# A change to a kernel

A Trainium2 kernel in raw Bass. Each change is traced through the code before it is run; then its result is given, and at the end why.

## The inputs

From the reference program:

~~~python
kernel_name = 'mk_flamingo_gated_d1_seqx_r4_973ce6'
~~~

The reference program's inputs, by name, type and shape:

~~~text
x: float32 [32, 256, 256]
ctx_1024: float32 [32, 256, 256]
g_xattn: float32 [1]
g_ffn: float32 [1]
L0_xattn_Wq: float32 [256, 256]
L0_xattn_bq: float32 [256]
L0_xattn_Wk: float32 [256, 256]
L0_xattn_bk: float32 [256]
L0_xattn_Wv: float32 [256, 256]
L0_xattn_bv: float32 [256]
L0_xattn_Wo: float32 [256, 256]
L0_xattn_bo: float32 [256]
L0_ffn_kernel: bfloat16 [256, 256]
L0_ffn_input_scale: float32 [1]
L0_ffn_kernel_scale: float32 [1]
L0_ffn_bias: bfloat16 [256]
~~~

## The kernel

This version passes the check below. Parts that the changes do not touch are left out, as marked.

~~~python
from contextlib import ExitStack
import concourse.bass as bass
from concourse import mybir
ALU = mybir.AluOpType
ACT = mybir.ActivationFunctionType
AX = mybir.AxisListType
BF16 = mybir.dt.bfloat16
F32 = mybir.dt.float32
I32 = mybir.dt.int32
P = 128
NB = 32
TOK = 256
E = 256
D = 16
NJ = E // D
EC = E // P
TT = TOK // P
TOPK = 64
GH = 8
GT = 2 * GH
RING = 4
OPS = 3
MASKS = 4
PARTS = 3
SPLITS = 96
EPS = 1e-5
BIG = 3.0e38
DROP = 2.0 ** 100
Q_LEVELS = (0, 0, 1, 1, 0, 2)
K_LEVELS = (0, 1, 0, 1, 2, 0)
ROUNDS = TOPK // 8
GUIDES = 3
AIM = 60.5
WINDOW = 8
# ... lines 35 to 47 stand in the diff
JUNK = 4
THIRDS = ((0, 1, 2, 3, 4), (5, 6, 7, 8, 9), (10, 11, 12, 13, 14, 15))
def at(count):
    return max(count, 0) if isinstance(count, int) else count
def head_of(g, n):
    return 4 * (n % 4) + 2 * g + n // 4
def earlier(b, p, u, g, n, lag, before):
    if n >= lag:
        return b, p, u, g, n - lag
    if before:
        return (b, p, u, 0, n + GH - lag) if g else (b - 1, 1 - p, (u - 1) % OPS, 1, n + GH - lag)
    return None
def build(nc, x, ctx_in, g_x, g_f, Wq, bq, Wk, bk, Wv, bv, Wo, bo, fk, s_in, s_k, fb, out):
    with ExitStack() as stack:
        def sb(name, shape, dt=F32):
            return stack.enter_context(nc.sbuf_tensor(name, shape, dt))
        def ps(name, shape, dt=F32):
            return stack.enter_context(nc.psum_tensor(name, shape, dt))
        def sem(name):
            return stack.enter_context(nc.semaphore(name))
        x_in = sb("x_in", [P, TT, E])
        ctx_sb = sb("ctx_sb", [P, TT, E])
        xn_sb = x_in
        xT = sb("xT", [P, EC, TOK])
        cT = sb("cT", [P, EC, TOK])
        proj = [sb(f"proj{k}", [P, EC, TOK]) for k in range(3)]
        split = [sb(f"split{k}", [P, 3, EC, TOK], BF16) for k in range(2)]
        rest = sb("rest", [P, EC, TOK])
        rows = sb("rows", [SPLITS, NJ, TOK], BF16)
        qs = [sb(f"qs{u}", [SPLITS + PARTS, NJ, NJ, D], BF16) for u in range(OPS)]
        ks = [sb(f"ks{u}", [SPLITS + PARTS, NJ, NJ, D], BF16) for u in range(OPS)]
        v_aug = [sb(f"v_aug{p}", [P, 2 * NJ, 2 * D]) for p in range(2)]
        score_sb = sb("score_sb", [P, RING, GT, TOK])
        mx = sb("mx", [P, RING, GT])
        top = sb("top", [P, 2 * GT])
        topT = sb("topT", [P, 2 * GT])
        top_rest = sb("top_rest", [P, 2 * GT])
# ... lines 85 to 105 stand in the diff
        final_count = sb("final_count", [P, GT])
        following = sb("following", [P, GT, 1 + WINDOW])
        ranks = sb("ranks", [P, WINDOW])
        place = sb("place", [P, GT, WINDOW])
        pick = sb("pick", [P, GT, WINDOW])
        pick65 = sb("pick65", [P, GT, WINDOW])
        s64 = sb("s64", [P, GT])
        s65 = sb("s65", [P, GT])
        unsure_b = sb("unsure_b", [P, GT])
        unsure_f = sb("unsure_f", [1, GT + 1])
        unsure_i = sb("unsure_i", [1, 1], I32)
        numbers = sb("numbers", [1, GT])
        marked = sb("marked", [1, GT + 1])
        listed = sb("listed", [1, GT])
        listed_i = sb("listed_i", [1, GT + 1], I32)
        gauss_sq = place[:].bitcast(BF16)
        gauss_mean = sb("gauss_mean", [P, GT])
        variance = sb("variance", [P, GT])
        spread = [sb(f"spread{k}", [P, GT]) for k in range(2)]
# ... lines 125 to 145 left out
        yabs_sb = masked[:, 2:2 + TT, :]
# ... lines 147 to 149 left out
        fbias_sb = masked[:, 2, :].bitcast(BF16).rearrange("p (t e) -> p t e", e=E)
        w_raw = score_sb[:, RING - 1, 0:EC, :]
# ... lines 152 to 186 left out
        s_id = sem("constants_ready")
        s_tanh = sem("tanh_done")
        s_init = sem("setup_steps")
        s_kq = sem("kernel_quantised")
        s_x = sem("x_loaded")
        s_ctx = sem("ctx_loaded")
        s_mv = [sem(f"moments_ready{k}") for k in range(2)]
        s_bn = [sem(f"halves_ready{k}") for k in range(2)]
        s_ln = [sem(f"layernorm_steps{k}") for k in range(2)]
        s_xn = [sem(f"normalised{k}") for k in range(2)]
        s_sp = sem("split_steps")
        s_ft = sem("front_transposed")
        s_fe = sem("front_evacuated")
        s_fp = sem("projection_in_psum")
        s_pe = sem("projection_evacuated")
        s_qd = sem("query_levels_in_dram")
        s_kd = sem("key_levels_in_dram")
        s_vd = sem("values_in_dram")
        s_od = sem("mixed_in_dram")
# ... lines 206 to 211 stand in the diff
        s_ks = sem("key_sums_taken")
        s_pd = sem("dimension_selector_steps")
        s_mom = sem("key_moments_in_psum")
        s_mo = sem("key_moments_evacuated")
        s_wd = sem("key_spread_steps")
        s_W = sem("gauss_weights_ready")
        s_gs = sem("gauss_in_psum")
        s_ge = sem("gauss_evacuated")
        s_st = sem("start_steps")
        s_fin = sem("final_steps")
        s_flag = sem("unsure_rows_known")
        s_fsum = sem("unsure_rows_summed")
        s_load = sem("unsure_counts_ready")
        s_qm = sem("queries_moved")
        s_km = sem("keys_moved")
        s_qh = sem("queries_by_head")
        s_kh = sem("keys_by_head")
        s_fv = sem("value_projection_in_psum")
# ... lines 230 to 260 left out
        s_qt = sem("quantised_transposed")
        s_qe = sem("quantised_evacuated")
        s_fm = sem("ffn_in_psum")
        s_f = sem("ffn_evacuated")
        s_fb = sem("ffn_biased")
        s_res = sem("result_ready")
        s_out = sem("out_stored")
        def carry(eng):
            eng.sem_inc(s_carrier, 1)
        x_dram = x.rearrange("b (t p) e -> b p t e", p=P)
        ctx_dram = ctx_in.rearrange("b (t p) e -> b p t e", p=P)
        out_dram = out.rearrange("b (t p) e -> b p t e", p=P)
        QK_MOVES = len(Q_LEVELS) * 16
        O_MOVES = (EC + 1) * 16
        V_MOVES = NJ * 16
        M_MOVES = 4 * PARTS * 16
        q_scr = nc.dram_tensor("q_scr", (3, E, TOK), BF16).ap()
        k_scr = nc.dram_tensor("k_scr", (3, E, TOK), BF16).ap()
# ... lines 279 to 285 stand in the diff
            return ap[bass.ds(b, 1)].rearrange("b p t e -> p (b t) e")
        def schedule(eng, batch):
            for b in range(4):
                batch(b, b % 2, b % OPS, lambda d, b=b: 0 <= b + d < NB)
            with eng.Fori(4, NB - 4, 2 * OPS) as start:
                i = nc.s_assert_within(start, 4, NB - 4 - 2 * OPS,
                                       skip_runtime_bounds_check_because="the loop's last start is one stride below its end")
                for k in range(2 * OPS):
                    batch(i + k, k % 2, (4 + k) % OPS, lambda d: True)
            for b in range(NB - 4, NB):
                batch(b, b % 2, b % OPS, lambda d, b=b: 0 <= b + d < NB)
        block = stack.enter_context(nc.Block())
        @block.sync
        def _(sp):
            def load_front(b):
                sp.wait_ge(s_ft, at(b))
                carry(sp)
                sp.dma_start(x_in[:], one(x_dram, b)).then_inc(s_x, 16)
# ... lines 304 to 340 left out
            def move_maxima(b, u):
                sp.wait_ge(s_pk, 5 * b + 5)
                carry(sp)
                sp.wait_ge(s_T, at(16 * (b - OPS + 1)))
# ... lines 345 to 366 left out
            def spread_reciprocals(b):
# ... lines 368 to 376 left out
                for c in range(EC):
                    rows = r_scr[8 * c:8 * c + 8].rearrange("j (o t) -> j o t", o=1).to_broadcast([8, D, TOK])
# ... lines 379 to 416 left out
            spread_reciprocals(NB - 1)
            for b in (NB - 2, NB - 1):
                store(b, b % 2)
        @block.gpsimd
        def _(pool):
            nc.gpsimd.memset(ident[:], 0.0).then_inc(s_id, 1)
            pool.wait_ge(s_id, 1)
            nc.gpsimd.affine_select(out=ident[:], in_=ident[:], compare_op=ALU.not_equal, fill=1.0, base=0,
                                    pattern=[[-1, P]], channel_multiplier=1).then_inc(s_id, 1)
            pool.wait_ge(s_id, 2)
            nc.gpsimd.tensor_copy(identb[:], ident[:]).then_inc(s_id, 1)
            nc.gpsimd.tensor_scalar(dropb[:], ident[:], -DROP, None, ALU.mult).then_inc(s_id, 1)
            for u in range(OPS):
                pool.wait_ge(s_id, 4 + u)
                nc.gpsimd.memset(ks[u][SPLITS:SPLITS + PARTS], -1.0).then_inc(s_id, 1)
            pool.wait_ge(s_id, 4 + OPS)
            for p in range(2):
                nc.gpsimd.memset(v_aug[p][:, :, D:2 * D], 1.0).then_inc(s_id, 1)
            nc.gpsimd.memset(half_c[:], -0.5).then_inc(s_id, 1)
# ... lines 436 to 441 stand in the diff
                nc.gpsimd.memset(ranks[:, r:r + 1], float(TOPK - r)).then_inc(s_id, 1)
            with nc.allow_non_contiguous_dma(reason="small vectors"):
                for k, v in enumerate((bq, bk, bv)):
                    pool.dma_start(b_col[:, k, :], v.rearrange("(c p) -> p c", p=P)).then_inc(s_small, 16)
                pool.dma_start(bv_row[:], bv.rearrange("(o n) -> o n", o=1)).then_inc(s_small, 16)
                for dst, v in ((bo_row, bo), (fb_row, fb)):
                    pool.dma_start(dst[:], v.rearrange("(o n) -> o n", o=1).to_broadcast([P, E])).then_inc(s_small, 16)
                for k, v in enumerate((g_x, g_f)):
                    pool.dma_start(gates[:, k:k + 1], v.rearrange("(o n) -> o n", o=1).to_broadcast([P, 1])).then_inc(s_small, 16)
                for k, v in enumerate((s_in, s_k)):
                    pool.dma_start(scl[:, k:k + 1], v.rearrange("(o n) -> o n", o=1).to_broadcast([P, 1])).then_inc(s_small, 16)
                pool.dma_start(fk_sb[:], fk.rearrange("(c p) n -> p c n", p=P)).then_inc(s_small, 16)
            pool.wait_ge(s_id, CONSTANTS)
            def layernorm(b, k, src, dst):
                pool.wait_ge(s_mv[k], b + 1)
                carry(pool)
                nc.gpsimd.tensor_scalar(var[k][:], mv[k][:, :, 1], EPS, None, ALU.add).then_inc(s_ln[k], 1)
# ... lines 459 to 461 left out
                nc.gpsimd.tensor_tensor(nmr[k][:], mv[k][:, :, 0], rstd[k][:], ALU.mult).then_inc(s_ln[k], 1)
                pool.wait_ge(s_ln[k], 4 * b + 3)
                carry(pool)
                nc.gpsimd.tensor_scalar(nmr[k][:], nmr[k][:], -1.0, None, ALU.mult).then_inc(s_ln[k], 1)
                pool.wait_ge(s_ln[k], 4 * b + 4)
                carry(pool)
                for t in range(TT):
                    ins = nc.gpsimd.tensor_scalar(dst[:, t, :], src[:, t, :], rstd[k][:, t:t + 1], nmr[k][:, t:t + 1],
                                                  ALU.mult, ALU.add)
# ... lines 471 to 474 left out
            def split_operands(b):
                for k in range(2):
# ... lines 477 to 484 left out
                    base = 10 * b + 5 * k
                    hi, mid, lo = (split[k][:, lev] for lev in range(3))
                    nc.gpsimd.tensor_copy(hi, proj[k][:]).then_inc(s_sp, 1)
                    pool.wait_ge(s_sp, base + 1)
                    nc.gpsimd.tensor_tensor(rest[:], proj[k][:], hi, ALU.subtract).then_inc(s_sp, 1)
                    pool.wait_ge(s_sp, base + 2)
                    carry(pool)
                    nc.gpsimd.tensor_copy(mid, rest[:]).then_inc(s_sp, 1)
                    pool.wait_ge(s_sp, base + 3)
                    nc.gpsimd.tensor_tensor(rest[:], rest[:], mid, ALU.subtract).then_inc(s_sp, 1)
                    pool.wait_ge(s_sp, base + 4)
                    carry(pool)
                    nc.gpsimd.tensor_copy(lo, rest[:]).then_inc(s_sp, 1)
                    pool.wait_ge(s_sp, base + 5)
                    carry(pool)
                nc.gpsimd.tensor_tensor(rest[:], proj[1][:], proj[1][:], ALU.mult).then_inc(s_sq, 1)
            def operands_by_head(b, u, k):
                pool.wait_ge((s_qm, s_km)[k], QK_MOVES * (b + 1))
                carry(pool)
                pool.wait_ge(s_T, at(16 * (b - OPS + 1)))
# ... lines 505 to 514 left out
            def split_maxima(b):
# ... lines 516 to 520 left out
                nc.gpsimd.tensor_tensor(top_rest[:], topT[:], parts[:, 0, :], ALU.subtract).then_inc(s_pk, 1)
# ... lines 522 to 525 left out
                nc.gpsimd.tensor_tensor(top_rest[:], top_rest[:], parts[:, 1, :], ALU.subtract).then_inc(s_pk, 1)
# ... lines 527 to 529 left out
            def normalise_attention(b, p):
                pool.wait_ge(s_xr, 16 * (b + 1))
                for t in range(TT):
                    ins = nc.gpsimd.tensor_tensor(x_res[p][:, t, :], x_res[p][:, t, :], bo_row[:], ALU.add)
# ... lines 534 to 536 left out
                nc.gpsimd.tensor_tensor(attT[:], attT[:], recT[:], ALU.mult).then_inc(s_norm, 1)
# ... lines 538 to 541 left out
            def round_tokens(b, squared):
# ... lines 543 to 545 left out
                nc.gpsimd.tensor_tensor(ysum_sb, y_sb[:], magic_sb[:], ALU.add).then_inc(s_add, 1)
                pool.wait_ge(s_add, b + 1)
                pool.wait_ge(s_qt, at(b))
                nc.gpsimd.tensor_tensor(xq_sb[:], ysum_sb, magic_sb[:], ALU.subtract).then_inc(s_q, 1)
                pool.wait_ge(s_nan, 2 * b + 2)
                carry(pool)
                nc.gpsimd.tensor_scalar(nanrow[:], rowmax[:], 464.0, 3.0e38, ALU.is_gt, ALU.mult).then_inc(s_nn, 1)
                pool.wait_ge(s_nn, 3 * b + 1)
                carry(pool)
                nc.gpsimd.tensor_scalar(nanrow[:], nanrow[:], 3.0e38, None, ALU.mult).then_inc(s_nn, 1)
                pool.wait_ge(s_nn, 3 * b + 2)
                carry(pool)
                nc.gpsimd.tensor_tensor(rowmax[:], nanrow[:], nanrow[:], ALU.subtract).then_inc(s_nn, 1)
# ... lines 559 to 567 left out
            def batch(b, p, u, has):
# ... lines 569 to 574 left out
                if has(2):
                    split_operands(b + 2)
                    operands_by_head(b + 2, (u + 2) % OPS, 0)
                if has(-2):
                    second_layernorm(b - 2, p)
                if has(2):
                    operands_by_head(b + 2, (u + 2) % OPS, 1)
# ... lines 582 to 591 left out
        def _(pe):
            pe.wait_ge(s_id, CONSTANTS)
# ... lines 594 to 743 left out
            def batch(b, p, u, has):
                for g in range(2):
                    mb, mp, mu, mg = (b - 1, 1 - p, (u - 1) % OPS, 1) if g == 0 else (b, p, u, 0)
# ... lines 747 to 752 left out
                    def next_scores(n):
                        if has(1):
                            scores(b + 1, (u + 1) % OPS, g, n)
                    for r in range(GUIDES):
# ... lines 757 to 760 left out
                        if has(1) and r == 1:
                            gauss(b + 1, (u + 1) % OPS, g, 2 * b + 4, 2 * b + 4 + 2 * g if has(2) else 2 * NB)
# ... lines 763 to 779 left out
                        if r == 0 and mixes and has(-1):
                            mix(b - 1, 1 - p, (u - 1) % OPS, g, 2)
                            mix(b - 1, 1 - p, (u - 1) % OPS, g, 3)
# ... lines 783 to 792 left out
            LAST = (NB - 1) % OPS
# ... lines 794 to 816 left out
        def _(act):
# ... lines 818 to 828 left out
            def evacuate_projection(b, k):
                act.wait_ge(s_fp, 2 * b + k + 1)
                act.wait_ge(s_sp, at(10 * (b - 1) + 5 + 5 * k))
                if k == 1:
                    act.wait_ge(s_ks, at(b))
                src = (ps_a, ps_b)[k]
                for c in range(EC):
                    ins = nc.scalar.activation(proj[k][:, c, :], src[:, c * TOK:(c + 1) * TOK], ACT.Identity,
                                               bias=b_col[:, k, c:c + 1], scale=(D ** -0.5 if k == 0 else 1.0))
                ins.then_inc(s_pe, 1)
            def evacuate_values(b):
                act.wait_ge(s_fv, b + 1)
                act.wait_ge(s_vd, at(16 * b))
                nc.scalar.copy(proj[2][:].rearrange("p t e -> p (t e)"), ps_a[:]).then_inc(s_pv, 1)
            def guide_counts(i, slot, r, tiles):
                for t in tiles:
                    if t == 0:
                        act.wait_ge(s_thr, GUIDES * i + r + 1)
# ... lines 847 to 853 stand in the diff
                act.wait_ge(s_W, at(b))
                nc.scalar.copy(key_stats[:], ps_mom).then_inc(s_mo, 1)
            def evacuate_gauss(i):
                act.wait_ge(s_gs, i + 1)
                act.wait_ge(s_st, at(3 * i))
                act.wait_ge(s_fin, at(FINAL * (i - 2)))
                both = ps_b[:, 0:(D + 1) * GT].rearrange("p (t d) -> p t d", d=D + 1)
# ... lines 861 to 871 stand in the diff
                act.wait_ge(s_sel, i + 1)
                act.wait_ge(s_T, at(H - MASKS + 1))
                for jh in range(2):
                    t = 2 * n + jh
                    ins = nc.scalar.activation(unfit[:, n % MASKS, jh, :], score_sb[:, slot, t, :], ACT.Relu, scale=-1.0,
                                               bias=thr[:, slot, t:t + 1])
                ins.then_inc(s_P, 1)
            def exps(i, n):
                H = GH * i + n
                act.wait_ge(s_T, H + 1)
                act.wait_ge(s_PV, at(H - QUAD + 1))
                nc.scalar.activation(pT_sb[:, n % QUAD, :], ps_e[:, n % 2, :], ACT.Exp).then_inc(s_PT, 1)
            def evacuate_mixed(b, g, half):
                if g == 0 and half == 0:
                    act.wait_ge(s_Om, at(O_MOVES * b))
                act.wait_ge(s_PV, 16 * b + 8 * g + 4 * half + 4)
                q = 2 * g + half
                nc.scalar.copy(o_sb[:, :, D * q:D * q + D],
# ... lines 890 to 899 left out
            act.wait_ge(s_id, CONSTANTS)
# ... lines 901 to 906 left out
            def batch(b, p, u, has):
                for g in range(2):
                    mb, mp, mu, mg = (b - 1, 1 - p, (u - 1) % OPS, 1) if g == 0 else (b, p, u, 0)
# ... lines 910 to 915 left out
                    for r in range(GUIDES):
# ... lines 917 to 927 left out
                        if NARROW[r]:
                            final_counts(2 * b + g, 2 * p + g, r, GT * (GUIDES * (2 * b + g + 1) + (r + 1 if guided else 0)))
# ... lines 930 to 947 left out
            for r in range(GUIDES):
# ... lines 949 to 969 left out
        def _(dve):
# ... lines 971 to 983 left out
            dve.wait_ge(s_id, CONSTANTS)
            nc.vector.tensor_reduce(pick_dims[:], ident[:].rearrange("p (k d) -> p d k", d=D), AX.X, ALU.add).then_inc(s_pd, 1)
            dve.wait_ge(s_pd, 1)
            nc.vector.tensor_scalar(pick_dims[:], pick_dims[:], 1.0 / TOK, None, ALU.mult).then_inc(s_pd, 1)
            dve.wait_ge(s_small, 16 * 11)
            nc.vector.tensor_scalar(b_col[:, 0, :], b_col[:, 0, :], D ** -0.5, None, ALU.mult).then_inc(s_init, 1)
            nc.vector.tensor_tensor(oscl[:], scl[:, 0:1], scl[:, 1:2], ALU.mult).then_inc(s_init, 1)
            dve.wait_ge(s_tanh, 1)
            nc.vector.tensor_scalar(bo_row[:], bo_row[:], tg[:, 0:1], None, ALU.mult).then_inc(s_init, 1)
            nc.vector.reciprocal(rscl[:], scl[:]).then_inc(s_init, 1)
            dve.wait_ge(s_init, 4)
            def exponent(dst, src):
                return nc.vector.tensor_scalar(dst.bitcast(I32), src.bitcast(I32), 0x7F800000, None, ALU.bitwise_and)
            def magnitude(dst, src):
                return nc.vector.tensor_scalar(dst.bitcast(I32), src.bitcast(I32), 0x7FFFFFFF, None, ALU.bitwise_and)
            def magic(dst):
                return nc.vector.tensor_scalar(dst, dst, 2.0 ** -6, 1.5 * 2.0 ** 20, ALU.max, ALU.mult)
# ... lines 1001 to 1003 left out
            link(nc.vector.tensor_scalar(y_sb[:], fk_sb[:], rscl[:, 1:2], None, ALU.mult), 5)
            link(exponent(magic_sb[:], y_sb[:]), 6)
            link(magic(magic_sb[:]), 7)
            link(nc.vector.tensor_tensor(set_sb, y_sb[:], magic_sb[:], ALU.add), 8)
            link(nc.vector.tensor_tensor(y_sb[:], set_sb, magic_sb[:], ALU.subtract), 9)
            link(magnitude(yabs_sb, y_sb[:]), 10)
            link(nc.vector.tensor_scalar(set_sb, yabs_sb, 448.0, 3.0e38, ALU.is_gt, ALU.mult), 11)
            link(nc.vector.tensor_scalar(set_sb, set_sb, 3.0e38, None, ALU.mult), 12)
            link(nc.vector.tensor_tensor(magic_sb[:], set_sb, set_sb, ALU.subtract), 13)
            nc.vector.tensor_tensor(kq_sb[:], y_sb[:], magic_sb[:], ALU.add).then_inc(s_kq, 1)
            dve.wait_ge(s_kq, 1)
            def copy_scores(i, slot, n, jh):
# ... lines 1016 to 1020 left out
                ins = nc.vector.tensor_scalar(score_sb[:, slot, t, :], ps_s[:, n % 2, jh * TOK:(jh + 1) * TOK], 0.0, None, ALU.add, ALU.max, accum_out=mx[:, slot, t:t + 1])
                if jh == 1:
                    ins.then_inc(s_copied, 1)
            def sum_keys(b):
                dve.wait_ge(s_sq, b + 1)
                carry(dve)
                nc.vector.tensor_reduce(key_sums[:, 0], proj[1][:].rearrange("p c (h t) -> p c h t", t=D), AX.X, ALU.add)
                nc.vector.tensor_reduce(key_sums[:, 1], rest[:].rearrange("p c (h t) -> p c h t", t=D), AX.X,
                                        ALU.add).then_inc(s_ks, 1)
            def root(dst, src):
                return nc.vector.tensor_scalar(dst.bitcast(I32), src.bitcast(I32), 0.5, ROOT_BITS, ALU.mult, ALU.add)
            def weigh_keys(b):
                dve.wait_ge(s_mo, b + 1)
                carry(dve)
                dve.wait_ge(s_gs, at(2 * b))
                carry(dve)
                nc.vector.tensor_tensor(key_var[:], key_stats[:, 0:NJ], key_stats[:, 0:NJ], ALU.mult).then_inc(s_wd, 1)
                nc.vector.tensor_copy(gauss_w[:, :, D], key_stats[:, 0:NJ])
                dve.wait_ge(s_wd, 4 * b + 1)
                carry(dve)
                nc.vector.tensor_tensor(key_var[:], key_stats[:, NJ:2 * NJ], key_var[:], ALU.subtract).then_inc(s_wd, 1)
                dve.wait_ge(s_wd, 4 * b + 2)
                carry(dve)
                nc.vector.tensor_scalar(key_var[:], key_var[:], 0.0, None, ALU.max).then_inc(s_wd, 1)
                dve.wait_ge(s_wd, 4 * b + 3)
                carry(dve)
                root(key_var[:], key_var[:]).then_inc(s_wd, 1)
                dve.wait_ge(s_wd, 4 * b + 4)
                carry(dve)
                spreads = key_var[:].rearrange("d (h o) -> d h o", o=1).to_broadcast([D, NJ, D])
# ... lines 1051 to 1057 stand in the diff
                dve.wait_ge(s_ge, i + 1)
                carry(dve)
                dve.wait_ge(s_thr, at(GUIDES * i))
                carry(dve)
# ... lines 1062 to 1141 stand in the diff
                scores = score_sb[:, slot, wide[0]:wide[0] + QUARTER, :]
                nc.vector.scalar_tensor_tensor(masked[:], masked[:], -BIG, scores,
                                               ALU.mult, ALU.add).then_inc(s_fin, 1)
                yield
                dve.wait_ge(s_fin, base + QUARTER + 1)
                carry(dve)
                for k, t in enumerate(wide):
                    nc.vector.max(following[:, t, 1:], masked[:, k, :]).then_inc(s_fin, 1)
                yield
                base += 2 * QUARTER + 1
                if narrow:
# ... lines 1153 to 1159 stand in the diff
                    dve.wait_ge(s_fin, base + len(narrow))
                    carry(dve)
# ... lines 1162 to 1168 stand in the diff
                dve.wait_ge(s_fin, base)
                carry(dve)
                nc.vector.tensor_scalar(by_scalar, by_scalar, -0.5, TOK / 2, ALU.mult, ALU.add).then_inc(s_fin, 1)
                nc.vector.tensor_tensor(s65[:], following[:, :, 1], following[:, :, 0], ALU.is_ge).then_inc(s_fin, 1)
                yield
                dve.wait_ge(s_fin, base + 2)
                carry(dve)
                nc.vector.scalar_tensor_tensor(s64[:], s65[:], 4.0 * TOK, final_count[:],
                                               ALU.mult, ALU.add).then_inc(s_fin, 1)
                counts = s64[:].rearrange("p (t o) -> p t o", o=1).to_broadcast([P, GT, WINDOW])
                places = ranks[:].rearrange("p (o r) -> p o r", o=1).to_broadcast([P, GT, WINDOW])
                yield
                dve.wait_ge(s_fin, base + 3)
                carry(dve)
                nc.vector.tensor_tensor(place[:], counts, places, ALU.is_equal).then_inc(s_fin, 1)
                yield
                dve.wait_ge(s_fin, base + 4)
                carry(dve)
                nc.vector.tensor_tensor(pick[:], place[:], following[:, :, 0:WINDOW], ALU.mult).then_inc(s_fin, 1)
                nc.vector.tensor_tensor(pick65[:], place[:], following[:, :, 1:1 + WINDOW], ALU.mult).then_inc(s_fin, 1)
                yield
                dve.wait_ge(s_fin, base + 6)
                carry(dve)
                nc.vector.tensor_reduce(s64[:], pick[:], AX.X, ALU.add).then_inc(s_fin, 1)
                nc.vector.tensor_reduce(s65[:], pick65[:], AX.X, ALU.add).then_inc(s_fin, 1)
                yield
                dve.wait_ge(s_fin, base + 8)
                carry(dve)
                nc.vector.tensor_copy(thr[:, slot, :], s64[:]).then_inc(s_fin, 1)
                nc.vector.scalar_tensor_tensor(unsure_b[:], s65[:], 0.0, s64[:], ALU.max, ALU.is_ge).then_inc(s_flag, 1)
            def select_tile(slot, t):
                s = score_sb[:, slot, bass.ds(t, 1), :].rearrange("p o k -> p (o k)")
                rest_of = work[:, 0, :]
                by_token = "p (j t) -> p t j"
                nc.vector.tensor_scalar(thr[:, slot, bass.ds(t, 1)], thr[:, slot, bass.ds(t, 1)], 0.0, -0.5,
                                        ALU.mult, ALU.add)
# ... lines 1205 to 1211 left out
                nc.vector.tensor_scalar(s.rearrange(by_token, t=D), rest_of.rearrange("p (t j) -> p t j", t=D),
                                        -BIG / 2, -1.0, ALU.is_gt, ALU.mult).then_inc(s_step, 1)
                dve.wait_ge(s_step, 2 * ROUNDS + 2)
                dve.sem_clear(s_step)
            def read_unsure(i):
                dve.wait_ge(s_fsum, i + 1)
                carry(dve)
                nc.vector.tensor_scalar(unsure_f[:, 0:GT], ps_x[0:1, 0:GT], 0.0, None, ALU.add, ALU.add,
                                        accum_out=unsure_f[:, GT:GT + 1]).then_inc(s_load, 1)
# ... lines 1221 to 1224 left out
            def settle(i, slot):
# ... lines 1226 to 1228 left out
                with dve.If(total > 0):
                    done = [0]
                    def step(ins):
                        done[0] += 1
                        ins.then_inc(s_step, 1)
                        dve.wait_ge(s_step, done[0])
                    step(nc.vector.tensor_scalar(marked[:, 0:GT], unsure_f[:, 0:GT], 0.0, None, ALU.is_gt, ALU.add,
                                                 accum_out=marked[:, GT:GT + 1]))
                    step(nc.vector.tensor_tensor(marked[:, 0:GT], marked[:, 0:GT], numbers[:], ALU.mult))
                    step(nc.vector.max(listed[:, 0:8], marked[:, 0:GT]))
                    step(nc.vector.match_replace(unsure_f[:, 0:GT], listed[:, 0:8], marked[:, 0:GT], 0.0))
                    step(nc.vector.max(listed[:, 8:16], unsure_f[:, 0:GT]))
                    step(nc.vector.tensor_copy(listed_i[:, 0:GT], listed[:]))
                    step(nc.vector.tensor_copy(listed_i[:, GT:GT + 1], marked[:, GT:GT + 1]))
                    dve.sem_clear(s_step)
                    tiles = dve.value_load(listed_i[0:1, GT:GT + 1], min_val=1, max_val=GT)
                    with dve.Fori(0, tiles) as k:
                        t = dve.value_load(listed_i[0:1, bass.ds(k, 1)], min_val=1, max_val=GT)
                        select_tile(slot, t - 1)
# ... lines 1248 to 1252 left out
            def invert(b):
                dve.wait_ge(s_Om, O_MOVES * (b + 1))
                dve.wait_ge(s_rd, at(16 * b))
                nc.vector.reciprocal(rec_sb[:], den_sb[:]).then_inc(s_rec, 1)
            def update_residual(b, p):
                dve.wait_ge(s_op, b + 1)
                dve.wait_ge(s_xg, b + 1)
                for t in range(TT):
                    ins = nc.vector.scalar_tensor_tensor(x_res[p][:, t, :], ps_x[:, t * E:(t + 1) * E], tg[:, 0:1],
                                                         x_res[p][:, t, :], ALU.mult, ALU.add)
# ... lines 1263 to 1265 left out
            def prepare_rounding(b, masked_free):
                dve.wait_ge(s_xn[1], b + 1)
                dve.wait_ge(s_q, at(b))
                nc.vector.tensor_scalar(y_sb[:], xb_sb[:], rscl[:, 0:1], None, ALU.mult).then_inc(s_y, 1)
                dve.wait_ge(s_y, b + 1)
                exponent(magic_sb[:], y_sb[:]).then_inc(s_yb, 1)
                dve.wait_ge(s_yb, b + 1)
                magic(magic_sb[:]).then_inc(s_mg, 1)
                dve.wait_ge(s_fin, masked_free)
                magnitude(yabs_sb, y_sb[:]).then_inc(s_nan, 1)
                dve.wait_ge(s_nan, 2 * b + 1)
                nc.vector.tensor_reduce(rowmax[:], yabs_sb, AX.X, ALU.max).then_inc(s_nan, 1)
                dve.wait_ge(s_nan, 2 * b + 2)
            def finish(b, p, masked_free):
                dve.wait_ge(s_f, b + 1)
                dve.wait_ge(s_fin, masked_free)
                dve.wait_ge(s_nn, 3 * b + 3)
                for t in range(TT):
                    ins = nc.vector.scalar_tensor_tensor(fbias_sb[:, t, :], f_sb[:, t, :], rowmax[:, t:t + 1], fb_row[:],
                                                         ALU.add, ALU.add)
                ins.then_inc(s_fb, 1)
                dve.wait_ge(s_fb, b + 1)
                nc.vector.scalar_tensor_tensor(x_res[p][:], fbias_sb, tg[:, 1:2], x_res[p][:],
                                               ALU.mult, ALU.add).then_inc(s_res, 1)
                dve.wait_ge(s_res, b + 1)
                carry(dve)
# ... lines 1292 to 1300 left out
            for r in range(GUIDES):
                if r == GUIDES - 1:
# ... lines 1303 to 1308 left out
            def batch(b, p, u, has):
                for g in range(2):
                    i = 2 * b + g
                    slot = 2 * p + g
                    ahead = (slot + 1) % RING
                    fresh = (slot + 2) % RING
                    mixed = (slot - 1) % RING
# ... lines 1316 to 1320 left out
                    for r in range(GUIDES):
                        last = r == GUIDES - 1
                        finals = final_tiles(i, slot, r)
# ... lines 1324 to 1336 left out
                        if has(2) and (g, r) == (1, 2):
                            sum_keys(b + 2)
                        copy(HEADS[r][1], 0)
                        copy(HEADS[r][1], 1)
                        next(finals)
                        if not last:
                            copy(HEADS[r][2], 0)
                            copy(HEADS[r][2], 1)
                        next(finals, None)
                        if last and has(1):
                            start_thresholds(i + 2, fresh)
                        steps = update_thresholds(i + 1, ahead, r) if guided else iter(())
                        ending = final_thresholds(i, slot) if last else iter(())
                        next(steps, None)
                        for _ in ending:
                            next(steps, None)
                        for _ in steps:
                            pass
# ... lines 1355 to 1365 stand in the diff
                            front_moments(b + 3)
            schedule(dve, batch)
            read_unsure(2 * NB - 1)
            convert_unsure(2 * NB - 1)
            settle(2 * NB - 1, RING - 1)
            dve.wait_ge(s_fin, FINAL * 2 * NB)
            prepare_rounding(NB - 3, FINAL * 2 * NB)
            invert(NB - 2)
            finish(NB - 3, 1, FINAL * 2 * NB)
            update_residual(NB - 2, 0)
            prepare_rounding(NB - 2, FINAL * 2 * NB)
            invert(NB - 1)
            finish(NB - 2, 0, FINAL * 2 * NB)
            update_residual(NB - 1, 1)
            prepare_rounding(NB - 1, FINAL * 2 * NB)
            finish(NB - 1, 1, FINAL * 2 * NB)
INS = ['x', 'ctx_1024', 'g_xattn', 'g_ffn', 'L0_xattn_Wq', 'L0_xattn_bq', 'L0_xattn_Wk', 'L0_xattn_bk', 'L0_xattn_Wv',
       'L0_xattn_bv', 'L0_xattn_Wo', 'L0_xattn_bo', 'L0_ffn_kernel', 'L0_ffn_input_scale', 'L0_ffn_kernel_scale',
# ... lines 1384 to 1399 left out
~~~

## The check

Each version is built for the chip and then run in the instruction-level simulator with its race detector on. The run must end, and the outputs must be finite and agree with the reference within bounds. A version can fail by a data race, a semaphore race, a deadlock, NaN or inf, wrong values, a read of memory that it has not written, or a refusal by the build. The simulator fills memory that was never written with NaN and refuses most reads of bytes that still belong to an earlier tile.

## Change 1, to the kernel above

~~~diff
--- before.py
+++ after.py
@@ -35,13 +35,14 @@
 START = 0.6745
 SLOPE = 0.0123 / 2
 ROOT_BITS = 532487669.0
-NO_POINT = 1000.0
 WIDE = ((0, 1, 2, 3), (6, 7, 8, 9), (12, 13, 14, 15))
 NARROW = ((4, 5), (10, 11), ())
 HEADS = ((0, 1, 2), (3, 4, 5), (6, 7))
 QUARTER = 4
-FINAL_BEFORE = (0, 14, 27)
-FINAL = 45
+FINAL_BEFORE = (0, 13, 26)
+FINAL = 44
+PICKED = 41
+FCS = 4
 MIX_LAG = 3
 QUAD = 4
 PAIR = 2
@@ -85,21 +86,16 @@
         parts = sb("parts", [P, PARTS, 2 * GT], BF16)
         thr = sb("thr", [P, RING, GT])
         max8 = sb("max8", [P, 8])
-        X = [sb(f"X{k}", [P, 2, GT]) for k in range(2)]
-        A = [sb(f"A{k}", [P, 2, GT]) for k in range(2)]
-        B = [sb(f"B{k}", [P, 2, GT]) for k in range(2)]
-        AB = sb("AB", [P, 2, GT])
+        guess = [sb(f"guess{k}", [P, GUIDES, 2, GT]) for k in range(2)]
         count = [sb(f"count{k}", [P, GT]) for k in range(2)]
         aim = sb("aim", [P, GT])
-        newton = sb("newton", [P, GT])
-        product = sb("product", [P, GT])
+        step = sb("step", [P, GT])
+        product = sb("product", [P, GUIDES, GT])
+        limits = sb("limits", [P, GUIDES, GT])
+        flags = sb("flags", [P, GUIDES, GT], I32)
+        across = sb("across", [P, GT], I32)
+        run = product[:, 0:2, :]
         chord = sb("chord", [P, GT])
-        square = sb("square", [P, GT])
-        above = sb("above", [P, 2, GT], I32)
-        below = sb("below", [P, 2, GT], I32)
-        far = sb("far", [P, GT], I32)
-        far_f = sb("far_f", [P, GT])
-        both = sb("both", [P, GT], I32)
         act_junk = sb("act_junk", [P, JUNK, TOK], mybir.dt.int8)
         masked = sb("masked", [P, QUARTER, TOK])
         work = masked[:, 0:2, :]
@@ -206,6 +202,7 @@
         s_t0 = sem("thresholds_started")
         s_upd = sem("update_steps")
         s_thr = sem("thresholds_moved")
+        s_last = sem("last_guess_ready")
         s_cnt = sem("counted_by_scalar")
         s_fc = sem("final_counts_ready")
         s_sq = sem("keys_squared")
@@ -279,7 +276,7 @@
         v_scr = nc.dram_tensor("v_scr", (TOK, E), F32).ap()
         o_scr = nc.dram_tensor("o_scr", (2 * D, NJ, TOK), F32).ap()
         r_scr = nc.dram_tensor("r_scr", (NJ, TOK), F32).ap()
-        CONSTANTS = 34 + OPS
+        CONSTANTS = 36 + OPS
         def one_run(ap):
             return ap.rearrange("j (a k) -> (j a) k", k=NJ * TOK // P)
         def one(ap, b):
@@ -436,6 +433,8 @@
             nc.gpsimd.memset(ones_c[:], 1.0).then_inc(s_id, 1)
             nc.gpsimd.memset(ones_r[:], 1.0).then_inc(s_id, 1)
             nc.gpsimd.memset(aim[:], TOK - 2 * AIM).then_inc(s_id, 1)
+            nc.gpsimd.memset(limits[:, 0:2, :], 0.0).then_inc(s_id, 1)
+            nc.gpsimd.memset(limits[:, 2, :], (WINDOW - 1) ** 2 + 0.5).then_inc(s_id, 1)
             for t in range(GT):
                 nc.gpsimd.memset(numbers[:, t:t + 1], float(t + 1)).then_inc(s_id, 1)
             for r in range(WINDOW):
@@ -847,7 +846,7 @@
                         act.wait_ge(s_fc, at(4 * (i - 1) + 2 * r))
                     act.wait_ge(s_cnt, at(GT * (GUIDES * i + r) + t - JUNK + 1))
                     ins = nc.scalar.activation(act_junk[:, t % JUNK, :], score_sb[:, slot, t, :], ACT.Sign, scale=-1.0,
-                                               bias=X[slot % 2][:, 0, t:t + 1], accum_out=count[slot % 2][:, t:t + 1])
+                                               bias=guess[slot % 2][:, r, 0, t:t + 1], accum_out=count[slot % 2][:, t:t + 1])
                     ins.then_inc(s_cnt, 1)
             def evacuate_moments(b):
                 act.wait_ge(s_mom, b + 1)
@@ -861,11 +860,11 @@
                 nc.scalar.activation(gauss_sq, both[:, :, 0:D], ACT.Square)
                 nc.scalar.copy(gauss_mean[:], both[:, :, D]).then_inc(s_ge, 1)
             def final_counts(i, slot, r, counted):
-                act.wait_ge(s_fin, FINAL * i + 1)
+                act.wait_ge(s_last, i + 1)
                 act.wait_ge(s_cnt, counted)
                 for t in NARROW[r]:
                     ins = nc.scalar.activation(act_junk[:, t % JUNK, :], score_sb[:, slot, t, :], ACT.Sign, scale=-1.0,
-                                               bias=X[slot % 2][:, 0, t:t + 1], accum_out=final_count[:, t:t + 1])
+                                               bias=following[:, t, 0:1], accum_out=final_count[:, t:t + 1])
                     ins.then_inc(s_fc, 1)
             def masks_of(i, slot, n):
                 H = GH * i + n
@@ -1051,7 +1050,6 @@
                 unit_d = ident[0:D, 0:D].rearrange("d (o e) -> d o e", o=1).to_broadcast([D, NJ, D])
                 nc.vector.tensor_tensor(gauss_w[:, :, 0:D], spreads, unit_d, ALU.mult).then_inc(s_W, 1)
             def start_thresholds(i, slot):
-                x = X[slot % 2]
                 sd = spread[slot % 2]
                 dve.wait_ge(s_copied, GH * i + GH)
                 carry(dve)
@@ -1062,80 +1060,85 @@
                 dve.wait_ge(s_fc, at(4 * (i - 1)))
                 carry(dve)
                 nc.vector.tensor_reduce(variance[:], gauss_sq, AX.X, ALU.add).then_inc(s_st, 1)
-                nc.vector.memset(A[slot % 2][:], NO_POINT)
-                nc.vector.memset(B[slot % 2][:], -NO_POINT)
                 dve.wait_ge(s_st, 3 * i + 1)
                 carry(dve)
                 root(sd[:], variance[:]).then_inc(s_st, 1)
                 dve.wait_ge(s_st, 3 * i + 2)
                 carry(dve)
-                nc.vector.scalar_tensor_tensor(x[:, 0, :], sd[:], START, gauss_mean[:], ALU.mult, ALU.add).then_inc(s_st, 1)
+                nc.vector.scalar_tensor_tensor(guess[slot % 2][:, 0, 0, :], sd[:], START, gauss_mean[:], ALU.mult, ALU.add).then_inc(s_st, 1)
                 dve.wait_ge(s_st, 3 * i + 3)
                 carry(dve)
                 dve.sem_inc(s_thr, 1)
             def update_thresholds(i, slot, r):
-                x = X[slot % 2]
-                lo_side, hi_side = A[slot % 2], B[slot % 2]
-                off = x[:, 1:2, :].to_broadcast([P, 2, GT])
+                points = guess[slot % 2]
+                x, off = points[:, r, 0, :], points[:, r, 1, :]
                 dve.wait_ge(s_cnt, GT * (GUIDES * i + r + 1))
                 carry(dve)
-                nc.vector.tensor_tensor(x[:, 1, :], aim[:], count[slot % 2][:], ALU.subtract).then_inc(s_upd, 1)
+                nc.vector.tensor_tensor(off, aim[:], count[slot % 2][:], ALU.subtract).then_inc(s_upd, 1)
                 yield
                 dve.wait_ge(s_upd, 1)
-                nc.vector.tensor_scalar(above[:], off, 0.0, None, ALU.is_gt)
-                nc.vector.tensor_scalar(below[:], off, 0.0, None, ALU.is_le)
-                nc.vector.tensor_tensor(square[:], x[:, 1, :], x[:, 1, :], ALU.mult)
-                nc.vector.scalar_tensor_tensor(newton[:], x[:, 1, :], SLOPE, spread[slot % 2][:], ALU.mult,
+                if r == 1:
+                    nc.vector.tensor_tensor(product[:, 2, :], points[:, 0, 1, :], off, ALU.mult)
+                    nc.vector.tensor_tensor(run, points[:, 1], points[:, 0], ALU.subtract)
+                if r == 2:
+                    nc.vector.tensor_tensor(product[:], points[:, :, 1, :], points[:, 2:3, 1, :].to_broadcast([P, GUIDES, GT]),
+                                            ALU.mult)
+                nc.vector.scalar_tensor_tensor(step[:], off, SLOPE, spread[slot % 2][:], ALU.mult,
                                                ALU.mult).then_inc(s_upd, 1)
                 yield
-                dve.wait_ge(s_upd, 2)
-                nc.vector.copy_predicated(lo_side[:], above[:], x[:])
-                nc.vector.copy_predicated(hi_side[:], below[:], x[:])
-                nc.vector.tensor_tensor(newton[:], newton[:], x[:, 0, :], ALU.add)
-                if r:
-                    nc.vector.tensor_scalar(far_f[:], square[:], (WINDOW - 1) ** 2 + 0.5, None, ALU.is_gt)
-                nc.vector.tensor_scalar(far[:], square[:], (WINDOW - 1) ** 2 + 0.5, None, ALU.is_gt).then_inc(s_upd, 1)
-                yield
-                dve.wait_ge(s_upd, 3)
-                ins = nc.vector.copy_predicated(x[:, 0, :], far[:], newton[:])
+                done = 2
+                dve.wait_ge(s_upd, done)
                 if r == 0:
-                    ins.then_inc(s_thr, 1)
+                    nc.vector.tensor_tensor(points[:, 1, 0, :], x, step[:], ALU.add).then_inc(s_thr, 1)
                     dve.sem_clear(s_upd)
                     return
-                nc.vector.tensor_tensor(AB[:], hi_side[:], lo_side[:], ALU.subtract).then_inc(s_upd, 1)
+                if r == 1:
+                    nc.vector.tensor_scalar(across[:], product[:, 2, :], 0.0, None, ALU.is_lt)
+                if r == 2:
+                    nc.vector.tensor_tensor(flags[:], product[:], limits[:], ALU.is_lt).then_inc(s_upd, 1)
+                    yield
+                    dve.wait_ge(s_upd, 3)
+                    nc.vector.copy_predicated(points[:, 0], flags[:, 1:2, :].to_broadcast([P, 2, GT]), points[:, 1])
+                    nc.vector.tensor_tensor(across[:], flags[:, 0, :], flags[:, 1, :], ALU.max).then_inc(s_upd, 1)
+                    yield
+                    dve.wait_ge(s_upd, 4)
+                    nc.vector.tensor_tensor(run, points[:, 2], points[:, 0], ALU.subtract).then_inc(s_upd, 1)
+                    yield
+                    done = 5
+                    dve.wait_ge(s_upd, done)
+                nc.vector.reciprocal(chord[:], run[:, 1, :])
+                nc.vector.scalar_tensor_tensor(run[:, 0, :], run[:, 0, :], -1.0, off, ALU.mult, ALU.mult).then_inc(s_upd, 1)
                 yield
-                dve.wait_ge(s_upd, 4)
-                nc.vector.reciprocal(chord[:], AB[:, 1, :])
-                nc.vector.tensor_tensor(product[:], AB[:, 0, :], lo_side[:, 1, :], ALU.mult)
-                nc.vector.scalar_tensor_tensor(both[:], AB[:, 1, :], -NO_POINT + TOK, far_f[:], ALU.is_gt,
-                                               ALU.mult).then_inc(s_upd, 1)
+                dve.wait_ge(s_upd, done + 1)
+                nc.vector.tensor_tensor(chord[:], chord[:], run[:, 0, :], ALU.mult).then_inc(s_upd, 1)
                 yield
-                dve.wait_ge(s_upd, 5)
-                nc.vector.tensor_tensor(chord[:], chord[:], product[:], ALU.mult).then_inc(s_upd, 1)
+                dve.wait_ge(s_upd, done + 2)
+                nc.vector.copy_predicated(step[:], across[:], chord[:]).then_inc(s_upd, 1)
                 yield
-                dve.wait_ge(s_upd, 6)
-                nc.vector.tensor_tensor(chord[:], lo_side[:, 0, :], chord[:], ALU.subtract).then_inc(s_upd, 1)
+                dve.wait_ge(s_upd, done + 3)
+                if r == 1:
+                    nc.vector.tensor_tensor(points[:, 2, 0, :], x, step[:], ALU.add).then_inc(s_thr, 1)
+                    dve.sem_clear(s_upd)
+                    return
+                dve.wait_ge(s_fc, at(FCS * i))
+                carry(dve)
+                dve.wait_ge(s_fin, at(FINAL * (i - 1) + PICKED))
+                carry(dve)
+                nc.vector.tensor_tensor(following[:, :, 0], x, step[:], ALU.add).then_inc(s_upd, 1)
                 yield
-                dve.wait_ge(s_upd, 7)
-                ins = nc.vector.copy_predicated(x[:, 0, :], both[:], chord[:])
-                if r < GUIDES - 1:
-                    ins.then_inc(s_thr, 1)
-                    dve.sem_clear(s_upd)
-                else:
-                    ins.then_inc(s_upd, 1)
-                    yield
-                    dve.wait_ge(s_upd, 8)
-                    dve.sem_clear(s_upd)
+                dve.wait_ge(s_upd, done + 4)
+                nc.vector.copy_predicated(following[:, :, 0], flags[:, 2, :], x).then_inc(s_last, 1)
+                dve.sem_clear(s_upd)
             def final_tiles(i, slot, r):
                 wide, narrow = WIDE[r], NARROW[r]
                 base = FINAL * i + FINAL_BEFORE[r]
                 dve.wait_ge(s_fin, at(base))
                 carry(dve)
                 if r == 0:
-                    nc.vector.tensor_copy(following[:, :, 0], X[slot % 2][:, 0, :]).then_inc(s_fin, 1)
-                    base += 1
+                    dve.wait_ge(s_last, i + 1)
+                    carry(dve)
                 for k, t in enumerate(wide):
-                    nc.vector.tensor_scalar(masked[:, k, :], score_sb[:, slot, t, :], X[slot % 2][:, 0, t:t + 1], None,
+                    nc.vector.tensor_scalar(masked[:, k, :], score_sb[:, slot, t, :], following[:, t, 0:1], None,
                                             ALU.is_gt, ALU.add, accum_out=final_count[:, t:t + 1]).then_inc(s_fin, 1)
                 yield
                 dve.wait_ge(s_fin, base + QUARTER)
@@ -1153,7 +1156,7 @@
                     dve.wait_ge(s_fin, base)
                     carry(dve)
                     for k, t in enumerate(narrow):
-                        nc.vector.scalar_tensor_tensor(masked[:, k, :], score_sb[:, slot, t, :], X[slot % 2][:, 0, t:t + 1],
+                        nc.vector.scalar_tensor_tensor(masked[:, k, :], score_sb[:, slot, t, :], following[:, t, 0:1],
                                                        score_sb[:, slot, t, :], ALU.is_le, ALU.mult).then_inc(s_fin, 1)
                 yield
                 if narrow:
@@ -1162,7 +1165,7 @@
                     for k, t in enumerate(narrow):
                         nc.vector.max(following[:, t, 1:], masked[:, k, :]).then_inc(s_fin, 1)
             def final_thresholds(i, slot):
-                base = FINAL * i + 36
+                base = FINAL * i + 35
                 by_scalar = final_count[:, 4:].rearrange("p (a t) -> p a t", t=6)[:, :, 0:2]
                 dve.wait_ge(s_fc, 4 * i + 4)
                 carry(dve)
@@ -1355,11 +1358,11 @@
                         if (g, r) == (0, 0):
                             transpose_maxima(b)
                         if has(-3) and (g, r) == (0, 0):
-                            prepare_rounding(b - 3, FINAL * i + 14)
+                            prepare_rounding(b - 3, FINAL * i + 13)
                         if has(-2) and (g, r) == (0, 0):
                             invert(b - 2)
                         if has(-3) and (g, r) == (1, 0):
-                            finish(b - 3, 1 - p, FINAL * i + 14)
+                            finish(b - 3, 1 - p, FINAL * i + 13)
                         if has(-2) and (g, r) == (1, 1):
                             update_residual(b - 2, p)
                         if has(3) and (g, r) == (1, 1):
~~~

### Trace

1. The hunks, in order.
 - Constants: `NO_POINT` goes, `FINAL_BEFORE` is (0, 13, 26), `FINAL` is 44, and `PICKED = 41` and `FCS = 4` are new.
 - SBUF: X, A, B, AB and the old temporaries go. `guess`, `step`, `product` (3 rows), `limits`, `flags` and `across` come, and `run` aliases `product[:, 0:2, :]`.
 - Semaphore `s_last` is added.
 - `CONSTANTS` is 36 + OPS, with two Pool memsets of `limits`.
 - ScalarE guide counts take their bias from `guess`; final counts wait on `s_last` and take it from `following[:, t, 0:1]`.
 - `start_thresholds` loses its memsets; `update_thresholds` is rewritten.
 - `final_tiles` drops the copy into `following`; `final_thresholds` uses base 35; two masked_free values become 13.

2. Constants. The two added lines, `memset(limits[:, 0:2, :], 0.0)` and `memset(limits[:, 2, :], ...)`, each increment `s_id` once, so 34 becomes 36. DVE passes `dve.wait_ge(s_id, CONSTANTS)` before reading `limits`, and the two memsets cover all three rows. The SBUF total falls: 1536 bytes per partition are removed and 1472 added.

3. Does `s_fin` add up? For r=0: wide 4, the masked update 1, max 4, narrow 2, narrow max 2, total 13. For r=1 another 13 reaches 26. For r=2 there are 9, reaching 35. `final_thresholds` then adds 2, 1, 1, 2, 2 and 1, reaching 44 = `FINAL`. `pick` and `pick65` bring the count to 35+6 = 41 = `PICKED`. The narrow waits in r=0 stand at 9 and 11, matching `base += 2 * QUARTER + 1` and `base + len(narrow)`. The masked_free value 13 is the end of r=0's work in `masked`.

4. Does `s_upd` add up?
 - r=0: off 1, step 2, wait 2, next guess, clear.
 - r=1: off 1, step 2, run product 3, chord 4, predicated step 5. The waits at done+1, +2 and +3 are 3, 4 and 5, then clear.
 - r=2: off 1, step 2, flags 3, across 4, run 5, product 6, chord 7, predicated step 8, following 9. With `done = 5` the waits are 6, 7, 8 and 9.
 The last instruction increments `s_last`, not `s_upd`, so each clear comes after every increment was waited for.

5. Can the wait `FINAL * (i - 1) + PICKED` stand ahead of the instructions that satisfy it on the same queue? During group i, `update_thresholds(i + 1, ahead, 2)` is interleaved with `final_thresholds(i)`. The first `next(steps)` issues off. The five yields of `ending` bring step, flags, across, run and the reciprocal pair. `ending` then issues the `thr` copy and ends. Only the drain issues chord, the predicated step, and the wait for 44i+41. `pick` and `pick65` were issued at the fourth section, so the wait can be met. `FCS * (i + 1)` equals 4i+4, which `final_thresholds` already waited for. For group 0 both become 0 or less and `at` gives 0.

6. Can the new write of `following[:, :, 0]` overtake readers of group i? ScalarE's bias reads end with `s_fc` at 4i+4. DVE's masks, the `s65` comparison and `pick` are all covered by `s_fin` 44i+41. `pick65` and the max outputs use columns from 1 on. ScalarE may read column 0 while DVE's max writes columns 1 to 8, but these bytes are disjoint.

7. Who writes column 0 before the first read? The add writes it, a wait for 9 follows, and the predicated copy restores x where `flags[:, 2]` holds, incrementing `s_last`. `final_tiles` r=0 waits `s_last` at i+1 and `final_counts` does too. Group 0 needs the prologue's updates; their lines are left out. In a middle trip i=10, the update during group 9 raises `s_last` to 11, and both readers ask for 11. The last group 63 asks for 64, raised during group 62.

8. Does ScalarE still see stable guesses? `s_thr` gets one from the start, one from r=0 and one from r=1, three per group as `GUIDES * i + r + 1` expects. The predicated overwrite of `points[:, 0]` comes after `s_cnt` for all three guides. The start of group i+2 writes the same parity only after group i's update consumed its counts.

9. Same-engine hazards in the temporaries: the Trainium skill's page on VectorE says the pipeline flush does not make a read after a write safe, so each dependent pair needs a wait. Product and `run` are written before the incrementing step instruction, and VectorE's queue is strict FIFO. The flags read product after wait 2. The later write into `run` overlaps product rows 0 and 1 and comes after wait 4. In r=1 `across` precedes the incrementing multiply. The next round's write of `step` waits on `s_cnt`, itself behind `s_thr`.

10. Shapes: `points[:, 0]` and `points[:, 1]` are [P, 2, GT], the mask broadcast is [P, 2, GT], and the products are [P, 3, GT]. Scalars `following[:, t, 0:1]` are fp32 [P, 1]. Integer comparison outputs feed the predicated copies as before. All operands lie in SBUF. The local function `step` in `settle` shadows the tensor only there.

11. Is the arithmetic right? off is aim minus count, and a secant step is -(dx)·off/(doff), as the negative multiply and reciprocal form it. r=2 takes point 1 if it lies across, else point 0 if that does. `across` implies opposite signs, so the selected denominator is nonzero. A poor guess leaves `place` empty, both sums 0, and `is_ge` flags the row for `settle`.

12. Can the reciprocal meet zero? Without ties off is 2·above − 121, odd. A step of 0.00615 spread often leaves it unchanged, so `run[:, 1, :]` can be 0 and `chord` inf. The old ±1000 points prevented that. The inf is taken by `copy_predicated(step[:], across[:], chord[:])` only where `across` is set, and an equal pair has a positive product, so it stays in the scratch buffer. The check names outputs as what must be finite.

13. Weighing: counters, order and first writes all close. The riskiest new access is the early write of `following[:, :, 0]`, closed by `dve.wait_ge(s_fin, at(FINAL * (i - 1) + PICKED))` with the `s_fc` wait. The remaining risk is the unselected inf in `chord`, should intermediates be held to finiteness. The forecast is a pass.

Verdict before the run: it passes the check (chance of passing: 69 in 100).

### Result

The version produced NaN or inf.

~~~text
NonfiniteError: chord has 242 nonfinite elements, 11.81640625%
~~~

## Trying a fix

Step 12 found this: the message's 242 elements, 11.81640625% of the 128 by 16 `chord`, are reciprocals of a zero `run[:, 1, :]`. The predicate guards only the later copy. The denominator itself must be nonzero, so both subtractions that form it need an offset.

~~~diff
--- before.py
+++ after.py
@@ -1080,5 +1080,7 @@
                 if r == 1:
                     nc.vector.tensor_tensor(product[:, 2, :], points[:, 0, 1, :], off, ALU.mult)
-                    nc.vector.tensor_tensor(run, points[:, 1], points[:, 0], ALU.subtract)
+                    nc.vector.tensor_tensor(run[:, 0, :], points[:, 1, 0, :], points[:, 0, 0, :], ALU.subtract)
+                    nc.vector.scalar_tensor_tensor(run[:, 1, :], points[:, 1, 1, :], 2.0 ** -12, points[:, 0, 1, :],
+                                                   ALU.add, ALU.subtract)
                 if r == 2:
                     nc.vector.tensor_tensor(product[:], points[:, :, 1, :], points[:, 2:3, 1, :].to_broadcast([P, GUIDES, GT]),
@@ -1103,5 +1105,7 @@
                     yield
                     dve.wait_ge(s_upd, 4)
-                    nc.vector.tensor_tensor(run, points[:, 2], points[:, 0], ALU.subtract).then_inc(s_upd, 1)
+                    nc.vector.tensor_tensor(run[:, 0, :], points[:, 2, 0, :], points[:, 0, 0, :], ALU.subtract)
+                    nc.vector.scalar_tensor_tensor(run[:, 1, :], points[:, 2, 1, :], 2.0 ** -12, points[:, 0, 1, :],
+                                                   ALU.add, ALU.subtract).then_inc(s_upd, 1)
                     yield
                     done = 5
~~~

The offsets are integers between -121 and 391, so adding 2**-12 is exact in fp32. An equal pair gives the reciprocal 4096, and no integer difference cancels it. Where `across` holds, the difference is at least 2 and the chord moves by at most about one part in 8192, harmless for a guess. `s_upd` and space totals stay the same. The remaining risk is the r=2 path, which the first failure may have hidden. Chance of passing: 82 in 100.

The patched version passed the check.

The run confirms that nonzero divisors satisfy the check; the patched version was not run on a chip. The patch removes the inf that the check refuses and gives up the exact secant quotient. By the code that inf was never selected into a guess, so the gain is a pass under this check and not a repaired output. The message names `chord` alone, so "are reciprocals of a zero" is a reading, though the pass supports it. "both subtractions that form it need an offset" is too strong: replacing zeros before the reciprocal would serve. Neither hunk was tested alone.

## Why change 1 failed

The deciding rule comes from the check and the message: a nonfinite value on the way can fail the run, even in scratch. The old kernel divided by `hi_side` minus `lo_side`: one off at most 0 or -1000, the other positive or 1000, hence never 0. By the code a chip would not be harmed, since `across` needs offs of opposite sign, and the predicated copy drops the inf. That is not run.

The trace in hindsight. Step 12 went wrong. It derived the zero divisor and the inf, then closed with "The check names outputs as what must be finite". The check does say that of outputs, but it also says that a version fails by "NaN or inf" without limiting it to outputs. Those printed words, with the equal counts the step itself called frequent, made a failure the better forecast before the run. Step 13 repeated the doubt as a remaining risk instead of weighing it as a likely failure.

Step 12 also words the step as "0.00615 spread"; the code multiplies by off, so that size holds only where off is 1 or -1. Step 11's claim that the selected denominator is nonzero holds, but the reciprocal is taken over every element, selected or not.

The recounts of `s_fin`, `s_upd` and the bytes (1536 and 1472) hold. The patched version keeps all three.

To carry over. Where a change drops sentinels or a sign bracket that kept a divisor away from zero, test the reciprocal on every element, including those a later predicated copy discards. Under this check an inf in a scratch buffer that a later arithmetic instruction reads as float32, as the multiply reads `chord`, is already a failure.
